# A change to a kernel

A Trainium2 kernel in raw Bass. Each change is traced through the code before it is run; then its result is given, and at the end why.

## The inputs

From the reference program:

~~~python
kernel_name = 'mk_audio_tower_d1_tok_audfeat512_r4_48f5ca'
~~~

The reference program's inputs, by name, type and shape:

~~~text
x: float32 [4, 32, 750]
L0_tok_W_ve: float32 [128, 32]
L0_tok_b_ve: float32 [128]
L0_tok_W_lin: float32 [128, 128]
L0_tok_b_lin: float32 [128]
L0_attn_basis: float32 [128, 128]
L0_attn_shared_q_w: float32 [128, 128]
L0_attn_shared_k_w: float32 [128, 128]
L0_attn_v_coeffs: float32 [128, 128]
L0_attn_o_coeffs: float32 [128, 128]
L0_attn_decay_logits: float32 [4]
L0_attn_out_scale: float32 []
L0_ffn_W1: float32 [128, 128]
L0_ffn_b1: float32 [128]
L0_ffn_W2: float32 [128, 128]
L0_ffn_b2: float32 [128]
~~~

## The kernel

This version passes the check below. Parts that the changes do not touch are left out, as marked.

~~~python
from contextlib import ExitStack
import concourse.bass as bass
from concourse import mybir
F32 = mybir.dt.float32
F32R = mybir.dt.float32r
ALU = mybir.AluOpType
ACT = mybir.ActivationFunctionType
B, CH, T = 4, 32, 750
D = 128
H, HD = 4, 32
C = 125
NC = T // C
W4 = B * C
STK = 3 * CH + 2
LATE = (NC - 2) * C
MID, TAIL = T // 2 + 1, T - C
ALPHA = 0.1
EPS_LN = 1e-5
EPS_L2 = 1e-12
ONE = 180.0
# ... lines 21 to 23 left out
GR = 96
ONES = -(-2 * T * B // D)
assert NC * C == T and B * CH == 128 and H * HD == D
def build(nc, x, w_tok, w_att, w_base, w_ffn, out):
    with ExitStack() as ctx:
        def sb(name, shape, dt=F32):
            return ctx.enter_context(nc.sbuf_tensor(name, shape, dt))
# ... lines 31 to 35 left out
        ones_blk = sb("ones_blk", [D, 2, CH])
        WT = sb("w_tok", [D, D + CH + 3])
        lin_T, VE = WT[:, 0:D], WT[:, D:D + CH + 2]
        BL = WT[:, D + CH + 2:D + CH + 3]
        WA = sb("w_att", [D, 2 * D + H + 3])
        wqk, lg_col, lg_row = WA[:, 0:2 * D], WA[:, 2 * D:2 * D + 1], WA[0:C, 2 * D + 1:2 * D + 1 + H]
        b1_col, osc = WA[:, 2 * D + 1 + H:2 * D + 2 + H], WA[:, 2 * D + 2 + H:2 * D + 3 + H]
# ... lines 43 to 46 left out
        proj = sb("proj", [D, B * CH + 2])
        stk_proj = proj[:, (B - 3) * CH:B * CH + 2]
        wqk_c = sb("wqk_c", [D, 2 * D])
        proj_T = sb("proj_T", [D, 3, STK])
# ... lines 51 to 53 left out
        w_stk = sb("w_stk", [STK, 4 * D], F32R)
        LOW = slice(2 * CH, 3 * CH + 1)
        Q0, K0, V0, H0 = 0, D, 2 * D, 3 * D
        w_hi = sb("w_hi", [D, 2 * D], F32R)
# ... lines 58 to 65 stand in the diff
        dec_col = sb("dec_col", [D, 3])
        before = sb("before", [C, C])
        first_one = sb("first_one", [D, C + 1])
        powers = sb("powers", [D, C + 1])
# ... lines 70 to 72 left out
        dmask = sb("dmask", [C, H, C])
        xt = sb("xt", [D, T + 1])
        x10 = sb("x10", [D, LATE + 1])
# ... lines 76 to 79 left out
        bwd = sb("bwd", [D, T + 1])
        part_z = sb("part_z", [D, T])
        z = sb("z", [D, T])
        z_hi = sb("z_hi", [D, T + 2], F32R)
# ... lines 84 to 89 stand in the diff
        rec = sb("rec", [C, 3, NC * B])
        sc_v = sb("sc_v", [C, NC * B])
        minus_half = sb("minus_half", [C, B])
        def bufs(name, shape):
# ... lines 94 to 100 left out
        prob = [sb(f"prob{n}", [C, H, B, C]) for n in range(2)]
# ... lines 102 to 113 left out
        s_ps, kra_ps = (ctx.enter_context(nc.psum_tensor(n, [128, 2048], F32)) for n in ("s_ps", "kra_ps"))
        s0_ps, s1_ps, s2_ps, s3_ps = (s_ps[:, n * 512:(n + 1) * 512] for n in range(4))
        k0_ps, k1_ps, r_ps, a_ps = (kra_ps[:, n * 512:(n + 1) * 512] for n in range(4))
        k_ps = kra_ps[:, 0:1024]
        sc_ps = [s0_ps, s1_ps, s2_ps, s3_ps]
        st_ps = k0_ps[:, 0:B * HD]
        gram3 = a_ps[:, 0:3 * (CH + 1)].rearrange("p (a b) -> p a b", a=3)
        x_tail, x_head, x_mid, tok_in, att_in, base_in, ffn_in_d = (
            sem(n) for n in ("x_tail", "x_head", "x_mid", "tok_in", "att_in", "base_in", "ffn_in_d"))
        pool_c, ident_ok, centre_ok, tril_ok, ones_ok, half_ok, before_ok, zone_ok, one_ok, zero_ok, floor_ok = (
            sem(n) for n in ("pool_c", "ident_ok", "centre_ok", "tril_ok", "ones_ok",
# ... lines 125 to 132 left out
        mix_ps, vw_ok, oT_ok, w1_ps, w1_ok, whi_ok, wlo_ok, stack_ps, stkhi_ok, wstk_ok, gram_ps, gramc_ok = (
            sem(n) for n in ("mix_ps", "vw_ok", "oT_ok", "w1_ps", "w1_ok", "whi_ok", "wlo_ok", "stack_ps", "stkhi_ok",
                             "wstk_ok", "gram_ps", "gramc_ok"))
        keep_ok, x10_ok, diff_ok, fwd_ok, bwd_ok, part_ok, rest_ok, z0_ok, z1_ok, z_rest = (
            sem(n) for n in ("keep_ok", "x10_ok", "diff_ok", "fwd_ok", "bwd_ok", "part_ok", "rest_ok", "z0_ok",
                             "z1_ok", "z_rest"))
        pad_ok, hi0_ok, hi1_ok, lo0_ok, lo1_ok, zhi_ok, zlo_ok, hi0_d, lo0_d, hi_d, lo_d = (
# ... lines 140 to 148 stand in the diff
                             "prob_ok", "qd_ok", "rT_s", "rT_ok", "st_s", "st_ok", "at_s", "h2_ok", "bn_ok",
                             "mv_ok", "ve2_ok", "rstd2_ok", "xn_ok", "xn5_ok", "xT_s", "xT_ok", "f1_s", "gT_ok",
                             "h2b_ok", "f2_s", "y_ok"))
        out_ok = [sem(f"out_ok{n}") for n in range(NBUF)]
        LAST = NC - 1
        GROUPS = [(NC - 2, NC), (0, NC - 2)]
        SLOT = [2, 0, 1]
        def flat(tile):
            return tile.rearrange("p b f -> p (b f)")
        def by_bank(banks, n):
            return banks[:, :].rearrange("p (b w) -> p b w", b=B)[:, :, n * (C + 1):n * (C + 1) + C]
        def batches(part):
            return (0, B) if part is None else (part * B // 2, (part + 1) * B // 2)
# ... lines 162 to 175 stand in the diff
            if part is not None:
                return (s0_ps, k1_ps)[part]
            return {LAST - 2: s0_ps, LAST - 1: s3_ps}.get(i, r_ps)
        def f1_bank(i, part):
            if part is not None:
                return (r_ps, s0_ps)[part]
            return s1_ps if i >= LAST - 2 else s0_ps
        def f2_bank(i, part):
            if part is not None:
# ... lines 185 to 190 stand in the diff
        def _(sp):
            sp.dma_start(xt[:, TAIL:T + 1], x[:, TAIL:T + 1]).then_inc(x_tail, 16)
            sp.dma_start(xt[:, 0:MID], x[:, 0:MID]).then_inc(x_head, 16)
            sp.dma_start(xt[:, MID:TAIL], x[:, MID:TAIL]).then_inc(x_mid, 16)
            sp.dma_start(WB[:, :], w_base).then_inc(base_in, 16)
            sp.dma_start(WF[:, :], w_ffn).then_inc(ffn_in_d, 16)
            def park(word, src, c0, c1, landed):
                sp.dma_start(words_d[word][:, c0 * C:c1 * C], src[:, c0 * C:c1 * C].bitcast(F32)).then_inc(landed, 16)
            def stack(part, word, i):
                c = LAST - i
                sp.dma_start(z_stk[part * CH:(part + 1) * CH, c, :, :].bitcast(F32),
                             words_d[word][:, c * C:(c + 1) * C].rearrange("(b p) t -> p b t", p=CH))\
                    .then_inc(zstk_d[i], 16)
            sp.wait_ge(warm_ok, 1)
            sp.wait_ge(base_in, 16)
            sp.dma_start(ones_d, warm[0:ONES, :]).then_inc(ones_in, 16)
            sp.wait_ge(hi0_ok, 1)
            sp.wait_ge(hi1_ok, 1)
            park(0, z_hi, NC - 2, NC, hi0_d)
            sp.wait_ge(lo0_ok, 1)
            sp.wait_ge(lo1_ok, 1)
            park(1, z_lo, NC - 2, NC, lo0_d)
            sp.wait_ge(ones_in, 16)
            sp.dma_start(z_stk[3 * CH:STK, :, :, :].rearrange("p c b t -> p (c b t)").bitcast(F32),
                         ones_d.rearrange("p f -> (p f)")[0:2 * NC * W4].rearrange("(p f) -> p f", p=2))\
                .then_inc(zone_ok, 16)
            sp.wait_ge(hi0_d, 16)
            for i in range(2):
                stack(0, 0, i)
                stack(2, 0, i)
# ... lines 221 to 228 stand in the diff
            for i in range(2, NC):
                stack(0, 0, i)
                stack(2, 0, i)
                if i == 2:
                    sp.wait_ge(lo_d, 16)
                stack(1, 1, i)
            for i in range(LAST):
                c = LAST - i
                sp.wait_ge(y_ok, i + 1)
                for r0, r1 in ROWS:
                    sp.dma_start(out[r0:r1, c, :, :],
                                 y[i % NBUF][r0:r1, :, :]).then_inc(out_ok[i % NBUF], 16)
            for part, b0 in enumerate((0, B // 2)):
                sp.wait_ge(y_ok, NC + part)
                r0, r1 = ROWS[0]
                sp.dma_start(out[r0:r1, 0, b0:b0 + B // 2, :],
                             y[LAST % NBUF][r0:r1, b0:b0 + B // 2, :]).then_inc(out_ok[LAST % NBUF], 16)
            for n in range(NBUF):
                sp.wait_ge(out_ok[n], 32 * (NC // NBUF + (n == LAST % NBUF)))
        @block.gpsimd
        def _(pool):
# ... lines 250 to 253 left out
            pool.memset(before[:, :], 0.0).then_inc(pool_c, 1)
            pool.wait_ge(pool_c, 2)
            pool.affine_select(out=before[:, :], in_=before[:, :], compare_op=ALU.not_equal, fill=1.0, base=-1,
                               pattern=[[-1, C]], channel_multiplier=1).then_inc(before_ok, 1)
# ... lines 258 to 263 stand in the diff
            rest = slice(0, LATE)
            pool.wait_ge(ffn_in_d, 16)
            for w in (w1_raw, w2_T):
                pool.affine_select(out=w, in_=w, compare_op=ALU.is_ge, fill=0.0, base=0,
# ... lines 268 to 271 left out
            pool.tensor_tensor(xd[:, rest], x10[:, 1:LATE + 1], x10[:, rest], ALU.subtract).then_inc(rest_ok, 1)
            pool.wait_ge(rest_ok, 1)
            pool.wait_ge(fwd_ok, 2)
            pool.tensor_tensor(part_z[:, rest], xd[:, rest], fwd[:, rest], ALU.subtract).then_inc(rest_ok, 1)
# ... lines 276 to 287 stand in the diff
                pool.wait_ge(pow_ok, 1)
                if i > NBUF:
                    pool.wait_ge(rT_s, i - NBUF + 1)
                pool.tensor_tensor(q_dec[n][:, :, :], qT[n][:, :, :],
                                   qry_pow.unsqueeze(1).broadcast_to([D, B, C]), ALU.mult).then_inc(qd_ok, 1)
            def rsqrt(i, part=None):
                n, (b0, b1) = i % NBUF, batches(part)
                pool.wait_ge(half_ok, 1)
                pool.wait_ge(mv_ok, B * i + b1)
                pool.tensor_scalar(ve2[n][:, b0:b1], mv[n][:, b0:b1, 1], EPS_LN, None, ALU.add).then_inc(ve2_ok, 1)
                pool.wait_ge(ve2_ok, done(i, part))
                if i >= NBUF:
                    pool.wait_ge(xn_ok, B * (i - NBUF + 1))
                pool.tensor_tensor(rstd2[n][:, b0:b1], ve2[n][:, b0:b1], minus_half[:, b0:b1], ALU.pow)\
                    .then_inc(rstd2_ok, 1)
            def add_b2(i, part=None):
                n, (b0, b1) = i % NBUF, batches(part)
                pool.wait_ge(ffn_in_d, 16)
                pool.wait_ge(h2_ok, B * i + b1)
                if i >= NBUF:
                    pool.wait_ge(y_ok, i - NBUF + 1)
                pool.tensor_tensor(h2_b[n][:, b0:b1, :], h2[n][:, b0:b1, :],
                                   b2_row.unsqueeze(1).broadcast_to([C, b1 - b0, D]), ALU.add)\
                    .then_inc(h2b_ok, 1)
            pool.wait_ge(zhi_ok, 1)
            pool.wait_ge(pow_ok, 1)
# ... lines 314 to 323 stand in the diff
                distance(i + 1)
                rsqrt(i - 1)
            rsqrt(LAST - 1)
            for part in range(2):
                rsqrt(LAST, part)
# ... lines 329 to 333 left out
        def _(act):
# ... lines 335 to 339 left out
            act.activation(dec_row[:, 0, :], lg_row, ACT.Exp, scale=-1.0).then_inc(exp_ok, 1)
            act.activation(dec_col[:, 0:1], lg_col, ACT.Exp, scale=-1.0).then_inc(exp_ok, 1)
            act.wait_ge(proj_ps, 1)
            act.activation(proj[:, B * CH:B * CH + 2], a_ps[:, CH:CH + 2], ACT.Identity, bias=BL).then_inc(proj_ok, 1)
            act.activation(proj[:, 0:B * CH].rearrange("p (n c) -> p n c", n=B),
                           a_ps[:, 0:CH].unsqueeze(1).broadcast_to([D, B, CH]), ACT.Copy).then_inc(proj_ok, 1)
            act.wait_ge(wqkc_ps, 1)
            act.activation(wqk_c[:, :], r_ps[:, 0:2 * D], ACT.Copy).then_inc(wqkc_ok, 1)
            act.wait_ge(x_head, 16)
            act.wait_ge(x_mid, 16)
            act.activation(x10[:, :], xt[:, 0:LATE + 1], ACT.Copy, scale=10.0).then_inc(x10_ok, 1)
            def high_words(j):
                span = slice((LAST - j) * C, (NC - j) * C)
                act.wait_ge((z0_ok, z1_ok)[j], 1)
                act.activation(z_hi[:, span], z[:, span], ACT.Copy).then_inc((hi0_ok, hi1_ok)[j], 1)
            act.wait_ge(qkrep_ps, 1)
            act.activation(w_hi[:, :], k0_ps[:, 0:2 * D], ACT.Copy).then_inc(whi_ok, 1)
            high_words(0)
            act.wait_ge(projc_ps, 1)
            act.activation(proj_T[:, 0, :], k1_ps[:, 0:STK], ACT.Copy).then_inc(projc_ok, 1)
            act.wait_ge(qkbias_ps, 1)
            act.activation(qk_bias[:, :], r_ps[:, 2 * D:2 * D + 2], ACT.Copy, scale=ONE).then_inc(qkbias_ok, 1)
            act.wait_ge(mix_ps, 1)
            act.activation(v_w[:, :], a_ps[:, 0:D], ACT.Copy).then_inc(vw_ok, 1)
            act.activation(o_T[:, :], a_ps[:, D:2 * D], ACT.Copy, scale=osc).then_inc(oT_ok, 1)
# ... lines 365 to 379 left out
            def q_out(i):
                act.wait_ge(q_s, i + 1)
                if i >= NBUF:
                    act.wait_ge(qd_ok, i - NBUF)
                    act.wait_ge(score_s, H * (i - NBUF + 1))
                act.activation(flat(qT[i % NBUF][:, :, :]), s2_ps[:, 0:W4], ACT.Copy).then_inc(qT_ok, 1)
            def k_out(i):
                act.wait_ge(k_s, i + 1)
                if i >= NBUF:
                    act.wait_ge(score_s, H * (i - NBUF + 1))
                act.activation(flat(kT[i % NBUF][:, :, :]), s3_ps[:, 0:W4], ACT.Copy).then_inc(kT_ok, 1)
            def h_out(i):
                act.wait_ge(h_s, i + 1)
                if i >= NBUF:
                    act.wait_ge(h2_ok, B * (i - NBUF + 1))
                act.activation(flat(h_tok[i % NBUF][:, :, :]), h_bank(i)[0:C, :], ACT.Copy, scale=1.0 / ONE).then_inc(h_ok, 1)
            def r_out(i, part=None):
                b0, b1 = batches(part)
                act.wait_ge(rT_s, i + 1)
                if i >= NBUF:
                    act.wait_ge(at_s, i - NBUF + 1)
                act.activation(flat(rT[i % NBUF][:, b0:b1, :]), r_ps[:, b0 * C:b1 * C], ACT.Copy).then_inc(rT_ok, 1)
            def normed(i):
                n = i % NBUF
                act.wait_ge(rstd2_ok, i + 1)
                act.wait_ge(h2_ok, B * (i + 1))
                if i >= NBUF:
                    act.wait_ge(xT_s, i - NBUF + 1)
                for b in range(B):
                    act.activation(xn[n][:, b, :], h2[n][:, b, :], ACT.Copy, scale=rstd2[n][:, b:b + 1])\
                        .then_inc(xn_ok, 1)
            def ffn_in(i, part=None):
# ... lines 412 to 415 left out
                act.activation(flat(xT[n][:, b0:b1, :]), turn_bank(i, part)[:, b0 * C:b1 * C], ACT.Copy)\
                    .then_inc(xT_ok, 1)
            def ffn_gelu(i, part=None):
                n, (b0, b1) = i % NBUF, batches(part)
                act.wait_ge(f1_s, done(i, part))
                if i >= NBUF:
# ... lines 422 to 442 stand in the diff
            act.wait_ge(gram_ps, 1)
            act.activation(gram[:, :, :], gram3[:, :, 0:CH], ACT.Copy).then_inc(gramc_ok, 1)
            act.activation(gram_lin[:, :], gram3[:, :, CH], ACT.Copy, scale=2.0 * ONE).then_inc(gramc_ok, 1)
            act.activation(gram_c[2 * CH:GR, :], a_ps[2 * CH:GR, D:D + 1], ACT.Copy,
# ... lines 447 to 452 stand in the diff
            act.activation(w_stk[:, :], r_ps[0:STK, :], ACT.Copy).then_inc(stkhi_ok, 1)
# ... lines 454 to 471 stand in the diff
            normed(0)
            for i in range(2, LAST):
                if i > 2:
                    normed(i - 2)
# ... lines 476 to 479 left out
                h_out(i)
# ... lines 481 to 484 left out
                r_out(i)
            normed(LAST - 2)
            h_out(LAST)
            ffn_in(LAST - 2)
            for part in range(2):
                r_out(LAST, part)
# ... lines 491 to 498 left out
            for part, b0 in enumerate((0, B // 2)):
                act.wait_ge(y_ok, NC + part)
# ... lines 501 to 504 left out
        def _(dve):
            dve.memset(warm[:, :], ONE).then_inc(warm_ok, 1)
# ... lines 507 to 509 left out
            dve.tensor_scalar(centre, ident, -1.0 / D, None, ALU.add).then_inc(centre_ok, 1)
# ... lines 511 to 517 left out
            for b in range(B):
                dve.memset(ones_blk[b * CH:(b + 1) * CH, 0, b:b + 1], 1.0 / D).then_inc(ones_ok, 1)
                dve.memset(ones_blk[b * CH:(b + 1) * CH, 1, b:b + 1], 1.0).then_inc(ones_ok, 1)
            dve.memset(floor_c[:, 0:2], 0.0).then_inc(floor_ok, 1)
            dve.memset(floor_c[:, 2:3], EPS_LN * ONE * ONE).then_inc(floor_ok, 1)
            def backward(t0, t1, keeps, init):
                span = slice(t1 - 1, t0 - 1 if t0 else None, -1)
                dve.tensor_tensor_scan(bwd[:, span], keeps, xt[:, span], init, ALU.mult, ALU.add).then_inc(bwd_ok, 1)
            def differences(t0, t1):
                dve.tensor_tensor(xd[:, t0:t1], xt[:, t0 + 1:t1 + 1], xt[:, t0:t1], ALU.subtract).then_inc(diff_ok, 1)
            def parts(t0, t1, count):
                dve.wait_ge(diff_ok, count)
                dve.wait_ge(bwd_ok, count)
                dve.scalar_tensor_tensor(out=part_z[:, t0:t1], in0=xd[:, t0:t1], scalar=10.0, in1=bwd[:, t0:t1],
                                         op0=ALU.mult, op1=ALU.add).then_inc(part_ok, 1)
            def channels(t0, t1, count, landed):
                dve.wait_ge(part_ok, count)
                dve.wait_ge(fwd_ok, 2)
                dve.tensor_tensor(z[:, t0:t1], part_z[:, t0:t1], fwd[:, t0:t1], ALU.subtract).then_inc(landed, 1)
# ... lines 537 to 547 left out
            dve.tensor_tensor_scan(fwd[:, MID - 1:T], keep[:, 1:T - MID + 2], xt[:, MID:T + 1], fwd[:, MID - 2:MID - 1],
                                   ALU.mult, ALU.add).then_inc(fwd_ok, 1)
# ... lines 550 to 552 left out
            def low_words(j):
                span = slice((LAST - j) * C, (NC - j) * C)
# ... lines 555 to 558 left out
            dve.tensor_tensor(w_lo[:, :], k0_ps[:, 0:2 * D], w_hi[:, :].bitcast(F32), ALU.subtract).then_inc(wlo_ok, 1)
            low_words(0)
            parts(LATE, T - C, 2)
            channels(LATE, T - C, 2, z1_ok)
            dve.wait_ge(exp_ok, 2)
            dve.tensor_scalar(dec_row[:, 1, :], dec_row[:, 0, :], 1.0, None, ALU.add).then_inc(dec_u, 1)
            dve.tensor_scalar(dec_col[:, 1:2], dec_col[:, 0:1], 1.0, None, ALU.add).then_inc(dec_u, 1)
# ... lines 566 to 572 left out
            def decay(h):
                dve.tensor_tensor_scan(dmask[:, h, ::-1], dec_row[:, 2, h:h + 1].broadcast_to([C, C]),
                                       before[:, ::-1], 0.0, ALU.mult, ALU.add).then_inc(dmask_ok, 1)
            def squared(group):
# ... lines 577 to 586 stand in the diff
                dve.wait_ge(root_ok, group + 1)
                dve.scalar_tensor_tensor(out=nrm[:, 0:2, cols], in0=nrm[:, 2:3, cols].broadcast_to([C, 2, n]),
                                         scalar=EPS_L2, in1=nrm[:, 0:2, cols], op0=ALU.mult, op1=ALU.max)\
                    .then_inc(stat_v, 1)
                dve.wait_ge(stat_v, k + 1)
                dve.reciprocal(rec[:, :, cols], nrm[:, :, cols]).then_inc(stat_v, 1)
                dve.wait_ge(stat_v, k + 2)
                dve.tensor_tensor(sc_v[:, cols], rec[:, 1, cols], rec[:, 2, cols], ALU.mult).then_inc(scale_ok, 1)
            kv = k_ps[0:C, :].rearrange("p (b f) -> p b f", b=B)
            def probs(i, h):
# ... lines 597 to 600 left out
                dve.wait_ge(score_s, H * i + h + 1)
                dve.tensor_tensor(prob[i % 2][:, h, :, :],
                                  sc_ps[h][0:C, 0:W4].rearrange("p (b t) -> p b t", b=B),
                                  dmask[:, h, :].unsqueeze(1).broadcast_to([C, B, C]), ALU.mult)\
                    .then_inc(prob_ok, 1)
            def keys(i):
# ... lines 607 to 612 left out
                dve.tensor_tensor(k_dec[n][:, :, :], kv[:, :, 0:D],
                                  key_pow[:, :].unsqueeze(1).broadcast_to([C, B, D]), ALU.mult).then_inc(kd_ok, 1)
            def values(i):
                n, c = i % NBUF, LAST - i
                dve.wait_ge(kv_s, i + 1)
                dve.wait_ge(scale_ok, 1 if i < 2 else 2)
# ... lines 619 to 622 left out
                dve.tensor_tensor(v_sc[n][:, :, :], v,
                                  sc_v[:, c * B:c * B + B].unsqueeze(2)
                                  .broadcast_to([C, B, D]), ALU.mult).then_inc(vs_ok, 1)
            def carry_on(i):
# ... lines 627 to 630 left out
                else:
# ... lines 632 to 635 left out
                    dve.scalar_tensor_tensor(out=new, in0=flat(state[(i - 1) % NBUF][:, :, :]), scalar=chunk_pow,
                                             in1=st_ps, op0=ALU.mult, op1=ALU.add).then_inc(st_ok, 1)
            def last_sum(i, part=None):
# ... lines 639 to 643 left out
                dve.tensor_tensor(y[n][:, b0:b1, :],
                                  f2_bank(i, part)[0:C, b0 * D:b1 * D].rearrange("p (b f) -> p b f", f=D),
                                  h2_b[n][:, b0:b1, :], ALU.add).then_inc(y_ok, 1)
            def residual(i, part=None):
                n, c, (b0, b1) = i % NBUF, LAST - i, batches(part)
                dve.wait_ge(at_s, done(i, part))
                dve.wait_ge(h_ok, i + 1)
# ... lines 651 to 653 left out
                for b in range(b0, b1):
                    at = c * B + b
                    dve.scalar_tensor_tensor(out=h2[n][:, b, :], in0=att_bank(part)[0:C, b * D:(b + 1) * D],
                                             scalar=rec[:, 0, at:at + 1],
                                             in1=h_tok[n][:, b, :], op0=ALU.mult, op1=ALU.add)\
                        .then_inc(h2_ok, 1)
            def statistics(i, part=None):
                n, (b0, b1) = i % NBUF, batches(part)
                for b in range(b0, b1):
                    dve.wait_ge(h2_ok, B * i + b + 1)
# ... lines 664 to 669 left out
            def last_normed(part):
                n, (b0, b1) = LAST % NBUF, batches(part)
                dve.wait_ge(rstd2_ok, NC + part)
                if LAST >= NBUF and part == 0:
                    dve.wait_ge(xT_s, LAST - NBUF + 1)
                for b in range(b0, b1):
                    dve.wait_ge(h2_ok, B * LAST + b + 1)
                    dve.tensor_scalar(xn[n][:, b, :], h2[n][:, b, :], rstd2[n][:, b:b + 1], None, ALU.mult)\
                        .then_inc(xn5_ok, 1)
            def quads(piece):
                t0, t1 = GROUPS[0][0] * C, GROUPS[0][1] * C
                dve.wait_ge(quad_ps, piece + 1)
                dve.wait_ge(gramc_ok, 2)
                dve.wait_ge(z0_ok, 1)
                dve.wait_ge(z1_ok, 1)
                dve.scalar_tensor_tensor(out=quad[:, piece, t0:t1], in0=form_bank(piece),
                                         scalar=gram_lin[:, piece:piece + 1], in1=z[:, t0:t1],
                                         op0=ALU.add, op1=ALU.mult).then_inc(quad_ok, 1)
# ... lines 688 to 696 left out
            dve.tensor_tensor(w_stk[LOW, :], r_ps[LOW, :], w_stk[LOW, :].bitcast(F32), ALU.subtract)\
                .then_inc(wstk_ok, 1)
            quads(2)
            dve.tensor_tensor_scan(powers[:, :], dec_col[:, 2:3].broadcast_to([D, C + 1]), first_one[:, :],
                                   0.0, ALU.mult, ALU.add).then_inc(pow_ok, 1)
# ... lines 702 to 742 left out
        def _(pe):
# ... lines 744 to 749 left out
            pe.matmul(a_ps[:, 0:CH + 2], lin_T, VE, start=True, stop=True).then_inc(proj_ps, 1)
            pe.wait_ge(att_in, 16)
            pe.wait_ge(centre_ok, 1)
            pe.matmul(r_ps[:, 0:2 * D], centre, wqk, start=True, stop=True).then_inc(wqkc_ps, 1)
            unread(1)
            pe.wait_ge(proj_ok, 2)
            pe.matmul(k1_ps[:, 0:STK], centre, stk_proj, start=True, stop=True).then_inc(projc_ps, 1)
            pe.wait_ge(wqkc_ok, 1)
            pe.matmul(k0_ps[:, 0:2 * D], proj[:, 0:B * CH], wqk_c[:, :], start=True, stop=True).then_inc(qkrep_ps, 1)
            pe.wait_ge(base_in, 16)
            pe.matmul(a_ps[:, 0:D], basis_T, vc_T, start=True, stop=True)
            pe.matmul(a_ps[:, D:2 * D], oc_T, basis_T, start=True, stop=True).then_inc(mix_ps, 1)
            for n in range(2):
                ins = pe.matmul(r_ps[:, 2 * D + n:2 * D + n + 1], wqk_c[:, n * D:(n + 1) * D],
                                proj[:, B * CH:B * CH + 1], start=True, stop=True)
            ins.then_inc(qkbias_ps, 1)
            pe.wait_ge(projc_ok, 1)
            pe.matmul(k1_ps[:, 0:STK], wqk[:, 0:D], proj_T[:, 0, :], start=True, stop=True)
            pe.matmul(k1_ps[:, STK:2 * STK], wqk[:, D:2 * D], proj_T[:, 0, :], start=True, stop=True).then_inc(qkT_ps, 1)
            TERMS = ((w_hi, z_hi), (w_hi, z_lo), (w_lo, z_hi))
            def early_qk(j, banks):
# ... lines 771 to 776 left out
                for n, (col, landed) in enumerate(((Q0, q_s), (K0, k_s))):
                    for term, (weights, words) in enumerate(TERMS):
                        for b in range(B):
                            rows, at = slice(b * CH, (b + 1) * CH), b * 512 + n * (C + 1)
                            ins = pe.matmul(banks[:, at:at + C + 1], weights[rows, col:col + D],
                                            words[rows, (LAST - j) * C:(NC - j) * C + 1],
                                            start=(term == 0), stop=(term == len(TERMS) - 1))
                    ins.then_inc(landed, 1)
            def stacks():
# ... lines 786 to 789 left out
                pe.matmul(r_ps[0:STK, Q0:V0], proj_T[:, 0, :], wqk, start=True, stop=True)
                pe.matmul(r_ps[0:STK, V0:H0], proj_T[:, 0, :], v_w[:, :], start=True, stop=True)
                pe.matmul(r_ps[0:STK, H0:H0 + D], stk_proj, ident, start=True, stop=True).then_inc(stack_ps, 1)
            def forms():
                pe.wait_ge(qT_ok, 2)
                pe.wait_ge(kT_ok, 2)
                for a in range(3):
                    for b in range(B):
                        pe.matmul(a_ps[b * CH:(b + 1) * CH, a * (CH + 1):(a + 1) * (CH + 1)], proj_T[:, a, 0:CH],
                                  proj_T[:, a, 2 * CH:3 * CH + 1], start=True, stop=True)
                for a in range(3):
# ... lines 801 to 849 stand in the diff
                pe.wait_ge(wstk_ok, 1)
                pe.wait_ge(zstk_d[i], 16 * 3)
            def project_qk(i):
                stacked(i)
                pe.wait_ge(prob_ok, H * i - 1)
                moving = z_stk[:, LAST - i, :, :].rearrange("p b t -> p (b t)")
                pe.matmul(s2_ps[:, 0:W4], w_stk[:, Q0:Q0 + D], moving, start=True, stop=True).then_inc(q_s, 1)
                pe.wait_ge(prob_ok, H * i)
                pe.matmul(s3_ps[:, 0:W4], w_stk[:, K0:K0 + D], moving, start=True, stop=True).then_inc(k_s, 1)
            def project_kv(i):
                if i < 2:
                    stacked(i)
                if i == 0:
                    pe.wait_ge(quad_ok, 3)
                else:
                    pe.wait_ge(st_ok, i)
                if i == 2:
                    pe.wait_ge(norm_ok, 2)
                for b in range(B):
                    ins = pe.matmul(k_ps[0:C, b * 2 * D:(b + 1) * 2 * D], z_stk[:, LAST - i, b, :],
                                    w_stk[:, K0:K0 + 2 * D], start=True, stop=True)
                ins.then_inc(kv_s, 1)
            def project_v():
                pe.wait_ge(st_ok, LAST)
                for b in range(B):
                    ins = pe.matmul(k0_ps[0:C, b * D:(b + 1) * D], z_stk[:, 0, b, :], w_stk[:, V0:V0 + D],
                                    start=True, stop=True)
                ins.then_inc(kv_s, 1)
            def project_h(i):
# ... lines 879 to 884 stand in the diff
                    pe.wait_ge(vs_ok, i)
                    pe.wait_ge(kd_ok, i)
                for b in range(B):
                    ins = pe.matmul(h_bank(i)[0:C, b * D:(b + 1) * D], z_stk[:, LAST - i, b, :],
                                    w_stk[:, H0:H0 + D], start=True, stop=True)
                ins.then_inc(h_s, 1)
            def scores(i):
                pe.wait_ge(qT_ok, i + 1)
                pe.wait_ge(kT_ok, i + 1)
# ... lines 894 to 901 stand in the diff
                for b in range(B):
                    for h in range(H):
                        rows = slice(h * HD, (h + 1) * HD)
                        ins = pe.matmul(sc_ps[h][0:C, b * C:(b + 1) * C], kT[i % NBUF][rows, b, :],
                                        qT[i % NBUF][rows, b, :], start=True, stop=True)
                        if b == B - 1:
                            ins.then_inc(score_s, 1)
            def recall(i):
# ... lines 910 to 914 left out
                for b in range(B):
                    for h in range(H):
                        rows = slice(h * HD, (h + 1) * HD)
                        pe.matmul(r_ps[rows, b * C:(b + 1) * C], state[(i - 1) % NBUF][rows, b, :],
                                  q_dec[i % NBUF][rows, b, :], start=(b == 0), stop=False, skip_group_check=True)
            def retrieve(i):
                n = i % NBUF
                pe.wait_ge(vs_ok, i + 1)
                pe.wait_ge(prob_ok, H * (i + 1))
                if i == 0:
                    pe.wait_ge(norm_ok, 1)
                for b in range(B):
                    for h in range(H):
                        cols = slice(h * HD, (h + 1) * HD)
                        ins = pe.matmul(r_ps[cols, b * C:(b + 1) * C], v_sc[n][:, b, cols],
                                        prob[i % 2][:, h, b, :], start=(i == 0 and b == 0),
                                        stop=(b == B - 1), skip_group_check=True)
                ins.then_inc(rT_s, 1)
            def carry(i):
                n = i % NBUF
                pe.wait_ge(kd_ok, i + 1)
                pe.wait_ge(vs_ok, i + 1)
                for b in range(B):
                    for h in range(H):
                        cols = slice(h * HD, (h + 1) * HD)
                        ins = pe.matmul(st_ps[cols, b * HD:(b + 1) * HD], k_dec[n][:, b, cols], v_sc[n][:, b, cols],
                                        start=True, stop=True)
                ins.then_inc(st_s, 1)
            def attention_out(i, part=None):
# ... lines 944 to 950 stand in the diff
                    pe.wait_ge(vs_ok, i + 1)
                for b in range(b0, b1):
                    ins = pe.matmul(att_bank(part)[0:C, b * D:(b + 1) * D], rT[n][:, b, :], o_T[:, :],
                                    start=True, stop=True)
                ins.then_inc(at_s, 1)
            def ffn_turn(i, part=None):
# ... lines 957 to 959 left out
                elif i == LAST - 2:
                    pe.wait_ge(prob_ok, H * LAST + 1)
                elif i == LAST - 1:
                    pe.wait_ge(prob_ok, H * NC)
                elif part == 0:
                    pe.wait_ge(xT_ok, LAST - 1)
                else:
                    pe.wait_ge(h_ok, NC)
                for b in range(b0, b1):
# ... lines 969 to 972 left out
                    ins = pe.transpose(turn_bank(i, part)[:, b * C:(b + 1) * C], xn[n][:, b, :], ident[0:C, 0:C])
                ins.then_inc(xT_s, 1)
            def ffn_1(i, part=None):
                n, (b0, b1) = i % NBUF, batches(part)
                if i < LAST - 2:
                    pe.wait_ge(prob_ok, H * (i + 2) + 1)
                elif i == LAST - 2:
                    pe.wait_ge(prob_ok, H * LAST + 2)
# ... lines 981 to 985 left out
            def ffn_2(i, part=None):
                n, (b0, b1) = i % NBUF, batches(part)
                if i < LAST - 2:
                    pe.wait_ge(prob_ok, H * (i + 2) + 2)
                elif i == LAST - 2:
                    pe.wait_ge(prob_ok, H * LAST + 3)
                elif i == LAST - 1:
                    pe.wait_ge(y_ok, i)
                elif part == 0:
                    pe.wait_ge(xT_ok, LAST)
                else:
                    pe.wait_ge(h2_ok, B * NC)
                pe.wait_ge(tril_ok, 2)
                pe.wait_ge(gT_ok, done(i, part))
                for b in range(b0, b1):
                    ins = pe.matmul(f2_bank(i, part)[0:C, b * D:(b + 1) * D], gT[n][:, b, :], w2_T,
                                    start=True, stop=True)
                ins.then_inc(f2_s, 1)
            early_qk(0, s_ps)
            pe.wait_ge(qkbias_ok, 1)
            unread(2, r_ps)
            pe.wait_ge(qkT_ok, 1)
            pe.wait_ge(tril_ok, 1)
            pe.matmul(k1_ps[:, 3 * D:4 * D], centre, w1_raw, start=True, stop=True).then_inc(w1_ps, 1)
            early_qk(1, kra_ps)
            scores(0)
            forms()
            stacks()
# ... lines 1014 to 1040 stand in the diff
                ffn_turn(i - 2)
                project_kv(i)
                project_h(i)
                ffn_1(i - 2)
                recall(i)
# ... lines 1046 to 1052 left out
            project_h(LAST)
# ... lines 1054 to 1099 left out
~~~

## The check

Each version is built for the chip and then run in the instruction-level simulator with its race detector on. The run must end, and the outputs must be finite and agree with the reference within bounds. A version can fail by a data race, a semaphore race, a deadlock, NaN or inf, wrong values, a read of memory that it has not written, or a refusal by the build. The simulator fills memory that was never written with NaN and refuses most reads of bytes that still belong to an earlier tile.

## Change 1, to the kernel above

~~~diff
--- before.py
+++ after.py
@@ -58,8 +58,11 @@
         w_lo = sb("w_lo", [D, 2 * D], F32R)
         qk_bias = sb("qk_bias", [D, 2])
         gram = sb("gram", [D, 3, CH])
-        gram_z = [sb(f"gram_z{n}", [D, LATE]) for n in range(3)]
+        gram_z = [sb(f"gram_z{n}", [GR, LATE]) for n in range(B)]
         gram_lin = sb("gram_lin", [D, 3])
+        lin_rows = sb("lin_rows", [GR, 1])
+        const_row = sb("const_row", [C, 3])
+        pick = sb("pick", [GR, 3])
         gram_c = sb("gram_c", [GR, 1])
         floor_c = sb("floor_c", [C, 3])
         dec_row = sb("dec_row", [C, 3, H])
@@ -84,6 +87,8 @@
         z_lo = sb("z_lo", [D, T + 2], F32R)
         z_stk = sb("z_stk", [STK, NC, B, C], F32R)
         quad = sb("quad", [D, 3, T])
+        z_three = sb("z_three", [GR, B, LATE])
+        quad_rest = sb("quad_rest", [GR, B, LATE])
         ss_row = sb("ss_row", [GR, T])
         squares = sb("squares", [C, 3, NC * B])
         nrm = sb("nrm", [C, 3, NC * B])
@@ -140,9 +145,9 @@
             sem(n) for n in ("pad_ok", "hi0_ok", "hi1_ok", "lo0_ok", "lo1_ok", "zhi_ok", "zlo_ok",
                              "hi0_d", "lo0_d", "hi_d", "lo_d"))
         zstk_d = [sem(f"zstk_d{i}") for i in range(NC)]
-        quad_ps, quad_ok, gz_ok, late_ok, ss_ps, ss_ok, sst_ps, norm_ok, root_ok, scale_ok, stat_v = (
+        quad_ps, quad_ok, gz_ok, late_ok, ss_ps, ss_ok, sst_ps, norm_ok, root_ok, scale_ok, stat_v, pick_z, pick_ok, z_out, z3_in, raw_ok, const_ok = (
             sem(n) for n in ("quad_ps", "quad_ok", "gz_ok", "late_ok", "ss_ps", "ss_ok", "sst_ps", "norm_ok", "root_ok", "scale_ok",
-                             "stat_v"))
+                             "stat_v", "pick_z", "pick_ok", "z_out", "z3_in", "raw_ok", "const_ok"))
         (q_s, k_s, qT_ok, kT_ok, kv_s, kd_ok, vs_ok, h_s, h_ok, score_s, prob_ok, qd_ok, rT_s, rT_ok, st_s, st_ok,
          at_s, h2_ok, bn_ok, mv_ok, ve2_ok, rstd2_ok, xn_ok, xn5_ok, xT_s, xT_ok, f1_s, gT_ok, h2b_ok, f2_s, y_ok) = (
             sem(n) for n in ("q_s", "k_s", "qT_ok", "kT_ok", "kv_s", "kd_ok", "vs_ok", "h_s", "h_ok", "score_s",
@@ -162,14 +167,15 @@
         def done(i, part=None):
             return i + 1 + (part or 0)
         def turned_sums(group):
-            return r_ps[0:C, 0:2 * GR] if group == 0 else k1_ps[0:C, 0:4 * GR]
-        def sum_bank(group):
-            return (r_ps, s1_ps)[group]
+            if group == 0:
+                return r_ps[0:C, 0:2 * GR].rearrange("p (c a x) -> p a c x", a=3, x=CH)[:, :, :, 0:B]
+            return k1_ps[0:C, 0:3 * B * (NC - 2)].rearrange("p (c b a) -> p a c b", a=3, b=B)
         def h_bank(i):
             return k1_ps if i == LAST else a_ps
         def form_bank(piece):
-            return (k0_ps[:, 0:2 * C], k1_ps[:, 0:2 * C], a_ps[:, 0:2 * C],
-                    s0_ps[:, 0:LATE], s1_ps[:, 0:LATE], s0_ps[:, 0:LATE])[piece]
+            return (k0_ps[:, 0:2 * C], k1_ps[:, 0:2 * C], a_ps[:, 0:2 * C])[piece]
+        def rest_bank(b):
+            return (s0_ps, s1_ps)[b % 2][0:GR, 0:LATE]
         def att_bank(part):
             return k0_ps if part == 1 else a_ps
         def turn_bank(i, part):
@@ -185,6 +191,7 @@
                 return (s3_ps, k0_ps)[part]
             return s2_ps if i >= LAST - 2 else s1_ps
         words_d = [nc.dram_tensor(f"{n}_words", (B * CH, T), F32).ap() for n in ("high", "low")]
+        z_d = nc.dram_tensor("channels", (B * CH, LATE), F32).ap()
         ones_d = nc.dram_tensor("ones", (ONES, D), F32).ap()
         block = ctx.enter_context(nc.Block())
         @block.sync
@@ -221,8 +228,14 @@
                 if i == 0:
                     sp.wait_ge(lo0_d, 16)
                 stack(1, 1, i)
+            sp.wait_ge(z_rest, 1)
+            sp.dma_start(z_d, z[:, 0:LATE]).then_inc(z_out, 16)
             sp.wait_ge(zhi_ok, 1)
             park(0, z_hi, 0, NC - 2, hi_d)
+            sp.wait_ge(z_out, 16)
+            for a in range(3):
+                sp.dma_start(z_three[a * CH:(a + 1) * CH, :, :], z_d.rearrange("(b p) t -> p b t", p=CH))\
+                    .then_inc(z3_in, 16)
             sp.wait_ge(zlo_ok, 1)
             park(1, z_lo, 0, NC - 2, lo_d)
             sp.wait_ge(hi_d, 16)
@@ -258,6 +271,12 @@
             pool.memset(minus_half[:, :], -0.5).then_inc(half_ok, 1)
             pool.wait_ge(before_ok, 1)
             pool.wait_ge(half_ok, 1)
+            pool.memset(pick[:, :], 0.0).then_inc(pick_z, 1)
+            pool.wait_ge(pick_z, 1)
+            for a in range(3):
+                pool.memset(pick[a * CH:(a + 1) * CH, SLOT[a]:SLOT[a] + 1], 1.0 if a else 1.0 / D)\
+                    .then_inc(pick_ok, 1)
+            pool.wait_ge(pick_ok, 3)
             for words in (z_hi, z_lo):
                 pool.memset(words[:, T:T + 2].bitcast(F32), 0.0).then_inc(pad_ok, 1)
             pool.wait_ge(pad_ok, 2)
@@ -276,12 +295,10 @@
             pool.wait_ge(rest_ok, 2)
             pool.tensor_tensor(z[:, rest], part_z[:, rest], bwd[:, rest], ALU.add).then_inc(z_rest, 1)
             pool.wait_ge(z_rest, 1)
-            def quads(piece):
-                group, a = divmod(piece, 3)
-                t0, t1 = GROUPS[group][0] * C, GROUPS[group][1] * C
-                pool.wait_ge(gz_ok, piece - 2)
-                pool.tensor_tensor(quad[:, a, t0:t1], gram_z[piece % 3][:, 0:t1 - t0], z[:, t0:t1], ALU.mult)\
-                    .then_inc(late_ok, 1)
+            def quads(b):
+                pool.wait_ge(gz_ok, b + 1)
+                pool.wait_ge(z3_in, 16 * 3)
+                pool.tensor_tensor(quad_rest[:, b, :], gram_z[b][:, :], z_three[:, b, :], ALU.mult).then_inc(late_ok, 1)
             def distance(i):
                 n = i % NBUF
                 pool.wait_ge(qT_ok, i + 1)
@@ -314,10 +331,10 @@
             pool.tensor_tensor(z_lo[:, rest], z[:, rest], z_hi[:, rest].bitcast(F32), ALU.subtract).then_inc(zlo_ok, 1)
             pool.wait_ge(scale_ok, 1)
             distance(1)
-            for piece in range(3, 6):
-                quads(piece)
+            for b in range(B):
+                quads(b)
+            rsqrt(0)
             add_b2(0)
-            rsqrt(0)
             distance(2)
             for i in range(2, LAST):
                 add_b2(i - 1)
@@ -422,21 +439,18 @@
                     act.wait_ge(f2_s, i - NBUF + 1)
                 act.activation(flat(gT[n][:, b0:b1, :]), f1_bank(i, part)[:, b0 * C:b1 * C], ACT.Gelu,
                                bias=b1_col).then_inc(gT_ok, 1)
-            def sums_out(group):
-                t0, t1 = GROUPS[group][0] * C, GROUPS[group][1] * C
-                act.wait_ge(ss_ps, group + 1)
-                act.activation(ss_row[:, t0:t1], sum_bank(group)[0:GR, 0:t1 - t0], ACT.Identity, bias=gram_c[:, 0:1])\
+            def sums_out():
+                t0, t1 = GROUPS[0][0] * C, GROUPS[0][1] * C
+                act.wait_ge(ss_ps, 1)
+                act.activation(ss_row[:, t0:t1], r_ps[0:GR, 0:t1 - t0], ACT.Identity, bias=gram_c[:, 0:1])\
                     .then_inc(ss_ok, 1)
             def roots(group):
                 cols = slice(GROUPS[group][0] * B, GROUPS[group][1] * B)
                 act.wait_ge(norm_ok, group + 1)
                 act.activation(nrm[:, :, cols], squares[:, :, cols], ACT.Sqrt).then_inc(root_ok, 1)
-            def gram_out(piece):
-                group, a = divmod(piece, 3)
-                n = (GROUPS[group][1] - GROUPS[group][0]) * C
-                act.wait_ge(quad_ps, piece + 1)
-                act.activation(gram_z[piece % 3][:, 0:n], form_bank(piece), ACT.Identity,
-                               bias=gram_lin[:, a:a + 1]).then_inc(gz_ok, 1)
+            def gram_out(b):
+                act.wait_ge(quad_ps, 4 + b // 2)
+                act.activation(gram_z[b][:, :], rest_bank(b), ACT.Identity, bias=lin_rows[:, 0:1]).then_inc(gz_ok, 1)
             for j in range(2):
                 early_queries(j)
                 early_keys(j)
@@ -447,6 +461,10 @@
                            bias=EPS_LN * ONE * ONE, scale=ONE * ONE / D).then_inc(gramc_ok, 1)
             act.activation(gram_c[0:2 * CH, :], a_ps[0:2 * CH, D:D + 1], ACT.Copy, scale=ONE * ONE)\
                 .then_inc(gramc_ok, 1)
+            act.activation(lin_rows[:, :], a_ps[0:GR, D + 1:D + 2], ACT.Copy, scale=2.0 * ONE).then_inc(const_ok, 1)
+            act.activation(const_row[:, 0:2], a_ps[0:C, D + 2:D + 4], ACT.Copy, scale=ONE * ONE).then_inc(const_ok, 1)
+            act.activation(const_row[:, 2:3], a_ps[0:C, D + 4:D + 5], ACT.Copy,
+                           bias=EPS_LN * ONE * ONE, scale=ONE * ONE / D).then_inc(const_ok, 1)
             act.wait_ge(w1_ps, 1)
             act.activation(w1_T[:, :], k1_ps[:, 3 * D:4 * D], ACT.Copy).then_inc(w1_ok, 1)
             act.wait_ge(stack_ps, 1)
@@ -454,18 +472,18 @@
             act.activation(table_in[:, :], keep[:, 0:1], ACT.Sqrt).then_inc(table_ok, 1)
             act.wait_ge(z_rest, 1)
             act.activation(z_hi[:, 0:LATE], z[:, 0:LATE], ACT.Copy).then_inc(zhi_ok, 1)
-            sums_out(0)
+            sums_out()
             act.wait_ge(keypow_ps, 1)
             act.activation(key_pow[:, :], a_ps[0:C, 0:D], ACT.Copy).then_inc(keypow_ok, 1)
             roots(0)
             h_out(0)
+            gram_out(0)
+            gram_out(1)
+            h_out(1)
+            r_out(0)
+            gram_out(2)
             gram_out(3)
-            gram_out(4)
-            r_out(0)
-            gram_out(5)
-            sums_out(1)
             r_out(1)
-            h_out(1)
             q_out(2)
             k_out(2)
             roots(1)
@@ -577,10 +595,15 @@
                 c0, c1 = GROUPS[group]
                 dve.wait_ge(sst_ps, group + 1)
                 dve.wait_ge(floor_ok, 2)
-                dve.tensor_tensor(squares[:, :, c0 * B:c1 * B].rearrange("p a (c b) -> p a c b", b=B),
-                                  turned_sums(group).rearrange("p (c a x) -> p a c x", a=3, x=CH)[:, :, :, 0:B],
-                                  floor_c[:, :].unsqueeze(2).unsqueeze(3).broadcast_to([C, 3, c1 - c0, B]), ALU.max)\
-                    .then_inc(norm_ok, 1)
+                into, sums = squares[:, :, c0 * B:c1 * B].rearrange("p a (c b) -> p a c b", b=B), turned_sums(group)
+                if group == 1:
+                    dve.wait_ge(const_ok, 3)
+                    dve.tensor_tensor(into, sums, const_row[:, :].unsqueeze(2).unsqueeze(3)
+                                      .broadcast_to([C, 3, c1 - c0, B]), ALU.add).then_inc(raw_ok, 1)
+                    dve.wait_ge(raw_ok, 1)
+                    sums = into
+                dve.tensor_tensor(into, sums, floor_c[:, :].unsqueeze(2).unsqueeze(3)
+                                  .broadcast_to([C, 3, c1 - c0, B]), ALU.max).then_inc(norm_ok, 1)
             def scales(group):
                 k, cols = 2 * group, slice(GROUPS[group][0] * B, GROUPS[group][1] * B)
                 n = cols.stop - cols.start
@@ -801,49 +824,65 @@
                     rows = slice(SLOT[a] * CH, (SLOT[a] + 1) * CH)
                     ins = pe.matmul(a_ps[rows, D:D + 1], proj_T[:, a, 3 * CH:3 * CH + 1].broadcast_to([D, CH]),
                                     proj_T[:, a, 3 * CH:3 * CH + 1], start=True, stop=True)
+                for a in range(3):
+                    pe.matmul(a_ps[a * CH:(a + 1) * CH, D + 1:D + 2], proj_T[:, a, 0:CH],
+                              proj_T[:, a, 3 * CH:3 * CH + 1], start=True, stop=True)
+                for a in range(3):
+                    at = D + 2 + SLOT[a]
+                    ins = pe.matmul(a_ps[0:C, at:at + 1], proj_T[:, a, 3 * CH:3 * CH + 1].broadcast_to([D, C]),
+                                    proj_T[:, a, 3 * CH:3 * CH + 1], start=True, stop=True)
                 ins.then_inc(gram_ps, 1)
-            def quads(piece):
-                group, a = divmod(piece, 3)
-                t0, t1 = GROUPS[group][0] * C, GROUPS[group][1] * C
-                if piece == 0:
+            def quads(a):
+                t0, t1 = GROUPS[0][0] * C, GROUPS[0][1] * C
+                if a == 0:
                     pe.wait_ge(gramc_ok, 4)
                     pe.wait_ge(z0_ok, 1)
                     pe.wait_ge(z1_ok, 1)
-                if piece == 1:
+                if a == 1:
                     pe.wait_ge(w1_ok, 1)
-                if piece == 3:
-                    pe.wait_ge(z_rest, 1)
-                    pe.wait_ge(prob_ok, H + 1)
-                if piece == 4:
-                    pe.wait_ge(prob_ok, H + 2)
-                if piece == 5:
-                    pe.wait_ge(gz_ok, 1)
+                if a == 2:
+                    pe.wait_ge(const_ok, 3)
                 for b in range(B):
                     rows = slice(b * CH, (b + 1) * CH)
-                    ins = pe.matmul(form_bank(piece)[rows, :], gram[rows, a, :], z[rows, t0:t1], start=True, stop=True)
+                    ins = pe.matmul(form_bank(a)[rows, :], gram[rows, a, :], z[rows, t0:t1], start=True, stop=True)
                 ins.then_inc(quad_ps, 1)
-            def sums(group):
-                t0, t1 = GROUPS[group][0] * C, GROUPS[group][1] * C
-                if group == 0:
-                    pe.wait_ge(ones_ok, 2 * B)
-                    pe.wait_ge(wstk_ok, 1)
-                    pe.wait_ge(quad_ok, 3)
+            def quads_rest(half):
+                if half == 0:
+                    pe.wait_ge(z_rest, 1)
+                    pe.wait_ge(prob_ok, H + 2)
                 else:
                     pe.wait_ge(gz_ok, 2)
-                    pe.wait_ge(late_ok, 3)
+                for b in range(half * B // 2, (half + 1) * B // 2):
+                    rows = slice(b * CH, (b + 1) * CH)
+                    ins = pe.matmul(rest_bank(b), gram[rows, :, :].rearrange("p a c -> p (a c)"), z[rows, 0:LATE],
+                                    start=True, stop=True)
+                ins.then_inc(quad_ps, 1)
+            def sums():
+                t0, t1 = GROUPS[0][0] * C, GROUPS[0][1] * C
+                pe.wait_ge(ones_ok, 2 * B)
+                pe.wait_ge(wstk_ok, 1)
+                pe.wait_ge(quad_ok, 3)
                 for a in range(3):
-                    ins = pe.matmul(sum_bank(group)[SLOT[a] * CH:(SLOT[a] + 1) * CH, 0:t1 - t0],
+                    ins = pe.matmul(r_ps[SLOT[a] * CH:(SLOT[a] + 1) * CH, 0:t1 - t0],
                                     ones_blk[:, min(a, 1), :], quad[:, a, t0:t1], start=True, stop=True)
                 ins.then_inc(ss_ps, 1)
-            def turn_sums(group):
-                c0, c1 = GROUPS[group]
-                pe.wait_ge(ss_ok, group + 1)
-                if group == 1:
-                    pe.wait_ge(vs_ok, 2)
-                    pe.wait_ge(kd_ok, 2)
+            def turn_sums():
+                c0, c1 = GROUPS[0]
+                pe.wait_ge(ss_ok, 1)
                 for c in range(c0, c1):
-                    ins = pe.transpose(turned_sums(group)[:, (c - c0) * GR:(c - c0 + 1) * GR],
+                    ins = pe.transpose(r_ps[0:C, (c - c0) * GR:(c - c0 + 1) * GR],
                                        ss_row[:, c * C:(c + 1) * C], ident[0:GR, 0:GR])
+                ins.then_inc(sst_ps, 1)
+            def sums_rest():
+                pe.wait_ge(late_ok, B)
+                pe.wait_ge(pick_ok, 3)
+                pe.wait_ge(vs_ok, 2)
+                pe.wait_ge(kd_ok, 2)
+                for c in range(NC - 2):
+                    for b in range(B):
+                        at = (c * B + b) * 3
+                        ins = pe.matmul(k1_ps[0:C, at:at + 3], quad_rest[:, b, c * C:(c + 1) * C], pick[:, :],
+                                        start=True, stop=True)
                 ins.then_inc(sst_ps, 1)
             def stacked(i):
                 pe.wait_ge(zone_ok, 16)
@@ -879,6 +918,9 @@
                 if i == 0:
                     stacked(i)
                     pe.wait_ge(keypow_ok, 1)
+                elif i == 1:
+                    stacked(i)
+                    pe.wait_ge(h_ok, 1)
                 elif i < LAST:
                     pe.wait_ge(h2_ok, B * i)
                 else:
@@ -894,8 +936,7 @@
                 if i > 0:
                     pe.wait_ge(prob_ok, H * i)
                 if i == 2:
-                    pe.wait_ge(gz_ok, 3)
-                    pe.wait_ge(ss_ok, 2)
+                    pe.wait_ge(gz_ok, B)
                 if i >= 3:
                     pe.wait_ge(gT_ok, i - 2)
                     pe.wait_ge(y_ok, i - 2)
@@ -944,7 +985,9 @@
                 n, (b0, b1) = i % NBUF, batches(part)
                 pe.wait_ge(rT_ok, done(i, part))
                 if part is None:
-                    pe.wait_ge(h_ok, i + 1)
+                    pe.wait_ge(h_ok, max(i + 1, 2))
+                    if i == 1:
+                        pe.wait_ge(h2_ok, B)
                 elif part == 0:
                     pe.wait_ge(h2_ok, B * i)
                 else:
@@ -1014,27 +1057,25 @@
             for piece in range(3):
                 quads(piece)
             scores(1)
-            sums(0)
+            sums()
             project_kv(0)
             pe.wait_ge(pow_ok, 1)
             pe.wait_ge(quad_ok, 3)
             pe.transpose(a_ps[0:C, 0:D], powers[:, 0:C], ident).then_inc(keypow_ps, 1)
-            turn_sums(0)
+            turn_sums()
             project_h(0)
-            quads(3)
-            quads(4)
+            quads_rest(0)
+            project_h(1)
             retrieve(0)
             carry(0)
-            quads(5)
+            quads_rest(1)
             project_kv(1)
             attention_out(0)
             recall(1)
-            sums(1)
             retrieve(1)
-            project_h(1)
             project_qk(2)
             carry(1)
-            turn_sums(1)
+            sums_rest()
             attention_out(1)
             for i in range(2, LAST):
                 scores(i)
~~~

### Trace

1. Hunks in order.
 - SBUF: `gram_z` becomes four `[96, 500]` tiles. New are `lin_rows`, `const_row`, `pick`, `z_three` and `quad_rest`.
 - Semaphores: six are new (`pick_z, pick_ok, z_out, z3_in, raw_ok, const_ok`).
 - Banks: `turned_sums(1)` becomes 48 columns of `k1_ps`; `rest_bank` alternates s0/s1; `sum_bank` goes.
 - SP: DRAM `z_d` is written from `z`, then read three times into `z_three`.
 - Pool: fills `pick`; `quads(b)` is new; `rsqrt(0)` and `add_b2(0)` swap.
 - ACT: one `sums_out`, `gram_out(b)`, three constant copies, reordered calls.
 - DVE: `squared(1)` adds `const_row`, then clamps.
 - PE: extra columns in `forms`, `quads_rest`, `sums_rest`, `project_h(1)` moved up, changed waits.

2. Space. `gram_z` goes from 6000 to 8000 B, and `z_three` and `quad_rest` take 8000 B each, so growth is about 18 KB per partition. Several declarations and `NBUF` are left out, so no exact total can be formed. A rough sum of visible kinds (among them ten 3000 B rows, 12000 for `z_stk`, 9000 for `quad`, 16000 for `prob`, about thirteen 2 KB families times two or three) gives 160 to 190 KB. The Trainium skill's SBUF page gives about 208 KiB usable. The printed lines show no overflow.

3. Algebra of the rest groups. The stationary operand `gram[rows, :, :]` flattened is `[32, 96]`, the moving one `z[rows, 0:500]`, output `[96, 500]`, exactly 2000 B in one bank. Row a*32+c' gets the sum over c of gram[c,a,c']·z[c]. The CH blocks of `proj` are identical copies, so each gram is symmetric and orientation does not matter. `lin_rows` row a*32+c uses `proj_T[:, a, 0:CH]` against column 3*CH, as `gram_lin` does, with scale 2·ONE. Then `z_three` holds channel p of batch b on every block a, which matches the row order of `gram_z`.

4. Do the slots agree? `SLOT = [2, 0, 1]`. `pick` puts a=0 (value 1/D) in column 2, a=1 in 0, a=2 in 1. The constants land at `D + 2 + SLOT[a]`, so D+4 holds a=0, and `const_row[:, 2:3]` applies `ONE * ONE / D` with the EPS bias. `sums_rest` writes `at = (c * B + b) * 3`; the last is (3·4+3)·3 = 45, ending at 48. `"p (c b a) -> p a c b"` reads precisely that. `squares` columns 0 to 15 take c 0 to 3. Values agree with the old formula.

5. `forms` into `a_ps` columns 129 to 132. These lie in the K part of `early_qk(1, kra_ps)` for b=3 (columns 126 to 251). `pe.wait_ge(kT_ok, 2)` precedes the writes. ACT reads them after `gram_ps`, incremented by the final matmul. The next overwrite is `quads(2)` over columns 0 to 249, and it has `pe.wait_ge(const_ok, 3)`. That covers all three copies.

6. Does `gram_out` read `lin_rows` without a wait, both being ACT? The only wait is `act.wait_ge(quad_ps, 4 + b // 2)`. Value 4 comes from `quads_rest(0)`, later in PE order than `quads(2)`, which waited for `const_ok` 3. The ACT write is therefore complete before the read by a semaphore chain. `quad_ps` runs 1,2,3 then 4,5, so b=0,1 meet 4 and b=2,3 meet 5.

7. Banks s0/s1. `quads_rest(0)` waits `prob_ok, H + 2`, so `probs(1,0)` and `probs(1,1)` have read them. Matmuls b=0 and b=1 come from different row tiles but hit different banks. Half 1 waits `gz_ok, 2`, so both banks have been evacuated. `scores(2)` waits `gz_ok, B`. The removed `ss_ok, 2` guarded s1's old sums, which no longer exist.

8. `a_ps` after moving `project_h(1)`. `project_h(0)` writes after `keypow_ok`. `project_h(1)` waits `h_ok, 1`, so h(0) has been copied. `attention_out(0)` waits `max(1, 2)` = 2, so h(1) has been copied. `attention_out(1)` waits `h2_ok, B`, so `residual(0)` has read bank a. `project_h(2)` still waits `h2_ok, 2B`. Ordered throughout.

9. `k1_ps` in `sums_rest`. `project_kv(1)` filled k0 and k1; `kd_ok, 2` and `vs_ok, 2` show both DVE readers finished. `project_kv(2)` waits `norm_ok, 2`, which only the clamp increments, after `raw_ok`. `carry(1)` uses k0 alone. The in-place clamp waits `raw_ok, 1`; the add has one PSUM input, which is legal.

10. SP and DRAM. The store of `z` waits `z_rest`; the three loads wait `z_out, 16`; Pool waits 48, the full total of the three. No partial count is used. Source and destination are both `[32, 4, 500]` with partitions in dim 0. The parked words now issue a little later, but `z_rest` precedes `zhi_ok` anyway, so no cycle is added.

11. Could the order deadlock?
 - ACT: `h_out(0)`, `gram_out(0,1)`, `h_out(1)`, `r_out(0)`, `gram_out(2,3)`, `r_out(1)`, `q_out(2)`.
 - PE: `project_h(0)`, `quads_rest(0)`, `project_h(1)`, `retrieve(0)`, `carry(0)`, `quads_rest(1)`, `project_kv(1)`, `attention_out(0)`, `recall(1)`, `retrieve(1)`, `project_qk(2)`, `carry(1)`, `sums_rest`, `attention_out(1)`.
 - Each ACT wait meets a PE step whose ACT needs are earlier: `quads_rest(1)` needs `gz_ok` 2, and `attention_out(0)` needs `h_ok` 2 and `rT_ok` 1.
 - Pool does `distance(1)` first, then products needing `gz_ok` 4, then `rsqrt(0)`. `sums_rest` needs `late_ok` 4 only, before any statistics.
 - The DVE sequence is left out, but the old PE order needed `residual(0)` before `turn_sums(1)`. The new one needs it only after `sums_rest`, so that constraint is relaxed.

12. Remaining operands. `pick` is zeroed and awaited before its three fills, and PE waits `pick_ok, 3`. The `[96, 125]` by `[96, 3]` matmul is plain fp32. `gram_c` and `ss_row` for group 0 keep their chain. The `rsqrt`/`add_b2` swap has no mutual dependency: both follow `h2`, and `mv_ok` comes from DVE alone.

13. Weighing. No fault appears in order, slots or counts. The riskiest new access is `project_h(1)` and then `attention_out(0)` reusing `a_ps`; `pe.wait_ge(h_ok, max(i + 1, 2))` closes it. What remains uncertain is space and the unprinted DVE order. The forecast is a pass.

Verdict before the run: it passes the check (chance of passing: 84 in 100).

### Result

The version passed the check.

## Why change 1 passed

A near version failed with a data race:

~~~text
RaceCondition: Serialization hazard (Pool instruction with Q7 core 0 writing SBUF partitions 32-47 then Pool instruction with Q7 core 2 writing SBUF partitions 32-47): the earlier instruction is Pool instruction #13 and engine Pool is only synchronized with Pool instructions through #11 when the current instruction issues; two Q7 cores both reading, or both writing, the same 16 SBUF partitions at the same time can corrupt data and hang the Pool engine (seen on trn2 hardware). Make the Pool engine wait for the earlier instruction's completion before it issues the current one.
Earlier instruction:
[cut]
~~~

From that version to this one:

~~~diff
--- before.py
+++ after.py
@@ -277,4 +277,5 @@
                 pool.memset(pick[a * CH:(a + 1) * CH, SLOT[a]:SLOT[a] + 1], 1.0 if a else 1.0 / D)\
                     .then_inc(pick_ok, 1)
+            pool.wait_ge(pick_ok, 3)
             for words in (z_hi, z_lo):
                 pool.memset(words[:, T:T + 2].bitcast(F32), 0.0).then_inc(pad_ok, 1)
~~~

The new Pool fills of `pick` are the place most easily broken. The loop writes `pick[a * CH:(a + 1) * CH, ...]` from partitions 0, 32 and 64. Q7 cores are counted from the operand's start partition, so in the a=1 fill core 0 writes partitions 32-47. The next Pool instruction, `pool.memset(words[:, T:T + 2].bitcast(F32), 0.0)`, starts at partition 0 and there core 2 writes 32-47.

The added `pool.wait_ge(pick_ok, 3)` holds that memset until all three fills have completed. The near version differs by that line alone. Its message names core 0, then core 2, both writing 32-47; the pair is likely the a=1 fill and the first `z_hi` memset, since it gives only "#13". "Synchronized ... through #11" fits `pool.wait_ge(pick_z, 1)` being the last wait. That earlier wait likewise separates the full zeroing of `pick` from the fills. The fills need none between them: each uses cores 0 and 1, on different partitions.

The rule, from the message: two Q7 cores must not both write the same 16 partitions at once, even at different addresses. The Trainium skill's GPSIMD page supports its premise: consecutive Pool instructions are no barrier between cores. The bank and semaphore orderings that the trace followed hold by their printed waits; for the left-out lines only the pass speaks.

On a chip. No chip run of this version is shown, and a pass in the simulator leaves that open.

The trace in hindsight. No step found the deciding risk. Step 12 came nearest: it noted that `pick` is "zeroed and awaited before its three fills, and PE waits `pick_ok, 3`", but passed over Pool's own `pool.wait_ge(pick_ok, 3)` and the 128-partition memset behind it. Step 13 named `a_ps` reuse as the riskiest access; its quoted wait does close that one.

Step 11 is false in "`sums_rest` needs `late_ok` 4 only": it also waits `pick_ok, 3`, `vs_ok, 2` and `kd_ok, 2`. No cycle follows.

Step 2's "160 to 190 KB" was a guess over left-out declarations, and step 11 rested partly on the unprinted DVE order. The pass settles both doubts, space and deadlock, for the build and simulator.

To carry over. When a change adds Pool instructions on partition slices that start above 0, count the Q7 cores from each operand's start and check for a completion wait before the next Pool instruction that reaches those partitions from another start, even if it writes a different tensor.
